# A change to a kernel

A Trainium2 kernel in raw Bass. Each change is traced through the code before it is run; then its result is given, and at the end why.

## The inputs

From the reference program:

~~~python
kernel_name = 'mk_gnn_preln_d2_gnn_r64_dba9a5'
~~~

The reference program's inputs, by name, type and shape:

~~~text
x: float32 [100000, 16]
src: int32 [50000]
dst: int32 [50000]
edge_attr_16: float32 [50000, 16]
edge_attr_8: float32 [50000, 8]
L0_gnn_W1: float32 [8, 64]
L0_gnn_b1: float32 [64]
L0_gnn_W2: float32 [64, 256]
L0_gnn_b2: float32 [256]
L0_gnn_root: float32 [16, 16]
L0_gnn_bias: float32 [16]
L0_gnn_ln_w: float32 [16]
L0_gnn_ln_b: float32 [16]
L1_gnn_W_msg: float32 [16, 256]
L1_gnn_b_msg: float32 [256]
L1_gnn_W_attn: float32 [16, 256]
L1_gnn_b_attn: float32 [256]
~~~

## The kernel

This version passes the check below. Parts that the changes do not touch are left out, as marked.

~~~python
from contextlib import ExitStack
import concourse.bass as bass
from concourse import mybir
F32 = mybir.dt.float32
I32 = mybir.dt.int32
BF16 = mybir.dt.bfloat16
ALU = mybir.AluOpType
ACT = mybir.ActivationFunctionType
X = mybir.AxisListType.X
N = 100000
E = 50000
C = 16
P = 125
T = E // P
CT = 8
CE = CT * P
NCH = T // CT
NP = N // P
NS = NP // NCH
W = C * C
HID = 64
K8 = 8
ENDS = 2 * T
EP = 100
EG = ENDS // EP
SPLITC = E // 8 // (NCH // 2)
NB = 10
NN = NP // NB
EPS = 1e-5
SKIP = float(1 << 20)
BIG = 3.0e38
LINKS1 = 52
STEPS = NCH * 4
class Chain:
    def __init__(self, sem):
        self.sem, self.count, self.loop = sem, 0, None
    def next(self):
        self.count += 1
        if self.loop is None:
            return self.count
        i, first, per = self.loop
        return i * per + (self.count - first * per)
    def enter(self, i, first, per):
        self.loop = (i, first, per)
        self.start = self.count
    def leave(self, times):
        per = self.loop[2]
        assert self.count - self.start == per, (self.count, self.start, per)
        self.count = self.start + times * per
        self.loop = None
def gnn_kernel(nc, x, src_cols, dst, dst_cols, ends, end_cols, ea16T, ea8T, W1, b1, W2, b2, root, bias, ln_w, ln_b,
               Wm, bm, Wa, ba, ident, fold, out, part=2):
    agg_tab = nc.dram_tensor("agg_tab", [N, C + 1], F32, kind="Internal").ap()
    ft_tab = nc.dram_tensor("ft_tab", [N, C], F32, kind="Internal").ap()
    x1_tab = nc.dram_tensor("x1_tab", [N, C], F32, kind="Internal").ap()
    stack_tab = nc.dram_tensor("stack_tab", [6 * C, E], BF16, kind="Internal").ap()
    flag_tab = nc.dram_tensor("flag_tab", [E], F32, kind="Internal").ap()
    with ExitStack() as ctx:
        def sb(name, shape, dt=F32):
            return ctx.enter_context(nc.sbuf_tensor(name, shape, dt))
        def sem(name):
            return ctx.enter_context(nc.semaphore(name))
        def sem2(name):
            return [sem(f"{name}_even"), sem(f"{name}_odd")]
        hb = sb("hb", [P, NP * C])
        ident_sb = sb("ident_sb", [128, 128])
# ... lines 67 to 82 left out
        live_e = sb("live_e", [128, ENDS])
        idx_e = sb("idx_e", [EP, EG], I32)
        bound0 = sb("bound0", [C + 1, ENDS])
        bound1 = sb("bound1", [128, 3, 2, ENDS])
        ARENA = 26000
        arena = sb("arena", [128, ARENA])
        place = [0]
        def carve(rows, cols, dt=F32):
            words = cols if dt != BF16 else cols // 2
            a = arena[0:rows, place[0]:place[0] + words]
            place[0] += words
            assert place[0] <= ARENA, place[0]
            return a if dt == F32 else a.bitcast(dt)
# ... lines 96 to 117 left out
        place[0] = 0
# ... lines 119 to 132 left out
        place[0] = base
# ... lines 134 to 140 left out
        place[0] = 0
        src1 = [carve(P, CT, I32) for _ in range(2)]
        rows1 = [carve(P, CT * C).rearrange("p (t c) -> p t c", c=C) for _ in range(2)]
        h1 = [carve(P, CT * C).rearrange("p (t c) -> p t c", c=C) for _ in range(2)]
        sq1 = carve(P, CT * C).rearrange("p (t c) -> p t c", c=C)
# ... lines 146 to 148 left out
        dsb = [carve(P, CE, I32) for _ in range(2)]
        dc1 = [carve(P, 2 * CT).rearrange("p (k t) -> p k t", k=2) for _ in range(2)]
        sc1 = [carve(P, CT, I32) for _ in range(2)]
        base1 = place[0]
        Sm = [carve(P, CT * P).rearrange("p (t e) -> p t e", t=CT) for _ in range(2)]
        Lm = [carve(P, CT * P).rearrange("p (t e) -> p t e", t=CT) for _ in range(2)]
        En = [carve(P, 4 * W).rearrange("p (t m w) -> p t m w", t=2, m=2) for _ in range(4)]
        Mx = [carve(128, 4 * P).rearrange("p (h e) -> p h e", h=2) for _ in range(2)]
        MT = [carve(P, 2 * W).rearrange("p (t w) -> p t w", t=2) for _ in range(2)]
        dd = [carve(P, 2 * W).rearrange("p (t w) -> p t w", t=2) for _ in range(2)]
        ex = [carve(P, 2 * W).rearrange("p (t w) -> p t w", t=2) for _ in range(2)]
        lnd = carve(P, 2 * W).rearrange("p (t w) -> p t w", t=2)
        Rd = [carve(P, 2 * W).rearrange("p (t w) -> p t w", t=2) for _ in range(2)]
        at = carve(P, 2 * W).rearrange("p (t w) -> p t w", t=2)
        wv = [carve(P, 2 * W).rearrange("p (t w) -> p t w", t=2) for _ in range(2)]
        vr = [carve(P, 2 * C).rearrange("p (t c) -> p t c", t=2) for _ in range(2)]
        fts = [carve(P, CT * C).rearrange("p (t c) -> p t c", t=CT) for _ in range(2)]
        top1, place[0] = place[0] - 2 * CT * C, base1
        bm_m, bm_x, bm_c, bm_w, bm_a, bm_r = (carve(128, 2 * ENDS).rearrange("p (h e) -> p h e", h=2) for _ in range(6))
        bm_nf, bm_sf = (carve(128, ENDS) for _ in range(2))
        end_ft = carve(EP, EG * C).rearrange("p (g c) -> p g c", g=EG)
        fin = [carve(P, NN * C) for _ in range(3)]
        assert place[0] <= top1
        bank = [ctx.enter_context(nc.psum_tensor(f"bank{i}", [128, 512], F32)) for i in range(8)]
        s_const = sem("s_const")
        s_dload = sem("s_dload")
# ... lines 175 to 216 left out
        l1_in = sem2("l1_in")
        l1_got = sem2("l1_got")
        l1_gate = sem("l1_gate")
        l1_ones = sem("l1_ones")
        l1_pre = sem("l1_pre")
        l1_A = sem("l1_A")
        l1_e = sem("l1_e")
        l1_T = sem("l1_T")
        l1_M = sem("l1_M")
        l1_MT = sem("l1_MT")
        l1_MTc = sem("l1_MTc")
        l1_B = sem("l1_B")
        l1_d = sem("l1_d")
        l1_ex = sem("l1_ex")
        l1_D = sem("l1_D")
        l1_ln = sem("l1_ln")
        l1_R = sem("l1_R")
        l1_w = sem("l1_w")
        l1_F = sem("l1_F")
        l1_Fc = sem("l1_Fc")
        l1_put = sem2("l1_put")
        b_d = sem("b_d")
        b_x = sem("b_x")
# ... lines 240 to 245 left out
        f_out = [sem(f"f_out{k}") for k in range(3)]
        def wait_pos(eng, s, value):
            if not (isinstance(value, int) and value <= 0):
                eng.wait_ge(s, value)
        def valid(i, k):
            return not isinstance(i, int) or 0 <= 8 * i + k < STEPS
        def run_slots(eng, slot):
            for k in range(8):
                slot(0, k)
            with eng.Fori(1, STEPS // 8) as i:
                for k in range(8):
                    slot(i, k)
            for k in range(4):
                slot(STEPS // 8, k)
        block = ctx.enter_context(nc.Block())
        def bcast_rows(ap, rows, cols):
            return ap.rearrange("(a n) -> a n", a=1).broadcast_to([rows, cols])
        x_part = x.rearrange("(p n) c -> p (n c)", p=P)
        @block.sync
        def _(sp):
# ... lines 266 to 288 left out
            def load(i, b):
                c = 2 * i + b
                if not (isinstance(i, int) and i == 0):
                    sp.wait_ge(l0_msg, c - 1)
                    sp.wait_ge(l0_seg, c - 1)
                sp.dma_start(src0[b], src_cols[:, bass.ds(c * CT, CT)]).then_inc(l0_in[b], 16)
                sp.dma_start(ea8[b], ea8T[:, bass.ds(c * CE, CE)]).then_inc(l0_in[b], 16)
                sp.dma_start(dstb[b], bcast_rows(dst[bass.ds(c * CE, CE)], P, CE)).then_inc(l0_in[b], 16)
                sp.dma_start(xin[b][:, CT:, :].rearrange("p t c -> p (t c)"),
                             x_part[:, bass.ds(c * NS * C, NS * C)]).then_inc(l0_in[b], 16)
                if b == 1:
                    if not (isinstance(i, int) and i == 0):
# ... lines 301 to 305 left out
            with sp.Fori(1, NCH // 2) as i:
                load(i, 0)
                load(i, 1)
            sp.wait_ge(l0_put[0], 128 * (NCH // 2))
            sp.wait_ge(l0_put[1], 128 * (NCH // 2))
            sp.wait_ge(l0_end, 16 * EG)
            sp.wait_ge(l0_rootc, NCH)
            sp.wait_ge(sp_out, 96 * (NCH // 2))
            for k in range(NB):
                if k >= 2:
# ... lines 316 to 322 left out
                return
            sp.wait_ge(n_x1, NB)
            sp.wait_ge(n_out, 16 * NB)
            def load1(i, b):
                c = 2 * i + b
                if not (isinstance(i, int) and i == 0):
                    sp.wait_ge(l1_F, 4 * (c - 1))
                sp.dma_start(src1[b], src_cols[:, bass.ds(c * CT, CT)]).then_inc(l1_in[b], 16)
                sp.dma_start(stk[b][0:6 * C, :], stack_tab[:, bass.ds(c * CE, CE)]).then_inc(l1_in[b], 16)
                sp.dma_start(flg[b], bcast_rows(flag_tab[bass.ds(c * CE, CE)], 128, CE)).then_inc(l1_in[b], 16)
                sp.dma_start(dsb[b], bcast_rows(dst[bass.ds(c * CE, CE)], P, CE)).then_inc(l1_in[b], 16)
            load1(0, 0)
            load1(0, 1)
            with sp.Fori(1, NCH // 2) as i:
                load1(i, 0)
                load1(i, 1)
            sp.wait_ge(l1_put[0], 128 * (NCH // 2))
            sp.wait_ge(l1_put[1], 128 * (NCH // 2))
            sp.wait_ge(b_put, 16 * EG)
            for k in range(NB + 2):
                if k < NB:
# ... lines 344 to 358 left out
            def gather(i, b):
                pool.wait_ge(l0_in[b], 64 * (i + 1))
                pool.sem_inc(l0_gate, 1)
                for t in range(CT):
                    pool.indirect_dma_start(out=xin[b][:, t, :], out_offset=None, in_=x,
                                            in_offset=bass.IndirectOffsetOnAxis(ap=src0[b][:, t:t + 1], axis=0)
                                            ).then_inc(l0_got[b], 16)
            def scatter(i, b):
                pool.wait_ge(l0_segc, 2 * i + b + 1)
                pool.sem_inc(l0_gate, 1)
                for t in range(CT):
                    pool.indirect_dma_start(out=agg_tab, out_offset=bass.IndirectOffsetOnAxis(ap=sc0[b][:, t:t + 1], axis=0),
                                            in_=segs[b][:, t, :], in_offset=None,
                                            bounds_check=N - 1, oob_is_err=False).then_inc(l0_put[b], 16)
# ... lines 373 to 395 left out
            def gather1(i, b):
                c = 2 * i + b
                pool.wait_ge(l1_in[b], 64 * (i + 1))
                if not (isinstance(i, int) and i == 0):
                    pool.wait_ge(l1_pre, c - 1)
                pool.sem_inc(l1_gate, 1)
                for t in range(CT):
                    pool.indirect_dma_start(out=rows1[b][:, t, :], out_offset=None, in_=x1_tab,
                                            in_offset=bass.IndirectOffsetOnAxis(ap=src1[b][:, t:t + 1], axis=0)
                                            ).then_inc(l1_got[b], 16)
            def scatter1(i, b):
                pool.wait_ge(l1_Fc, 2 * i + b + 1)
                pool.sem_inc(l1_gate, 1)
                for t in range(CT):
                    pool.indirect_dma_start(out=ft_tab, out_offset=bass.IndirectOffsetOnAxis(ap=sc1[b][:, t:t + 1], axis=0),
                                            in_=fts[b][:, t, :], in_offset=None,
                                            bounds_check=N - 1, oob_is_err=False).then_inc(l1_put[b], 16)
# ... lines 413 to 427 left out
        def _(pe):
            pe.wait_ge(s_const, 16 * 28)
            pe.wait_ge(s_ones, 1)
            def weights(i, b, s):
                c = 2 * i + b
                if not (isinstance(i, int) and i == 0 and b == 0 and s < 2):
                    pe.wait_ge(l0_prod, 4 * c + s - 1)
                for k in range(2):
                    t = 2 * s + k
                    ins = pe.matmul(bank[s % 2][0:P, k * W:(k + 1) * W], hid[b][:, t * P:(t + 1) * P], w2_sb[:, :],
                                    start=True, stop=True)
                ins.then_inc(l0_w, 1)
# ... lines 440 to 493 left out
            def edge_weights(i, k):
                b, s = (k % 8) // 4, k % 4
                n = 8 * i + k
                if s == 0:
                    if isinstance(i, int):
                        pe.wait_ge(l1_in[b], 64 * (n // 8 + 1))
                    else:
                        pe.wait_ge(l1_in[b], 64 * (i + k // 8 + 1))
                for t in range(2):
                    wait_pos(pe, l1_e, 2 * n + t - 1)
                    pe.matmul(bank[t][0:P, :], stk[b][:, (2 * s + t) * P:(2 * s + t + 1) * P], wstack[:, :],
                              start=True, stop=True).then_inc(l1_A, 1)
            def slot(i, k):
                if valid(i, k):
                    edge_weights(i, k)
                k -= 1
                if valid(i, k):
                    n = 8 * i + k
                    pe.wait_ge(l1_e, 2 * n + 2)
                    wait_pos(pe, l1_M, n)
                    for t in range(2):
                        for h in range(2):
                            ins = pe.transpose(bank[2][:, (2 * h + t) * P:(2 * h + t + 1) * P],
                                               En[k % 4][:, t, 1, h * 128:(h + 1) * 128], ident_sb[0:P, 0:P])
                    ins.then_inc(l1_T, 1)
                if valid(i, k - 1):
                    n, q, b, s = 8 * i + k - 1, (k - 1) % 2, ((k - 1) % 8) // 4, (k - 1) % 4
                    pe.wait_ge(l1_M, n + 1)
                    wait_pos(pe, l1_MTc, n)
                    for t in range(2):
                        for h in range(2):
                            ins = pe.transpose(bank[3][0:P, (2 * t + h) * 128:(2 * t + h + 1) * 128],
                                               Mx[q][:, h, t * P:(t + 1) * P], ident_sb[:, :])
                    ins.then_inc(l1_MT, 1)
                    pe.wait_ge(l1_MTc, n + 1)
                    wait_pos(pe, l1_d, n)
                    if s == 0:
                        wait_pos(pe, l1_Fc, (n // 4 if isinstance(n, int) else 2 * i + (k - 1) // 4) - 1)
                    for t in range(2):
                        tt = 2 * s + t
                        pe.matmul(bank[4][0:P, t * W:(t + 1) * W], Lm[b][:, tt, :], MT[q][:, t, :], start=True, stop=True)
                        for h in range(2):
                            ins = pe.matmul(bank[7][:, b * 96 + h * 16 + 2 * tt:b * 96 + h * 16 + 2 * tt + 2],
                                            MT[q][:, t, h * 128:(h + 1) * 128], Lm[b][:, tt, 0:P:P - 1],
                                            start=True, stop=True)
                    ins.then_inc(l1_B, 1)
                if valid(i, k - 2):
                    n, q, b, s = 8 * i + k - 2, k % 2, ((k - 2) % 8) // 4, (k - 2) % 4
                    pe.wait_ge(l1_ex, n + 1)
                    wait_pos(pe, l1_ln, n)
                    for t in range(2):
                        tt = 2 * s + t
                        pe.matmul(bank[5][0:P, t * W:(t + 1) * W], Sm[b][:, tt, :], ex[q][:, t, :], start=True, stop=True)
                        for h in range(2):
                            ins = pe.matmul(bank[7][:, b * 96 + 32 + h * 16 + 2 * tt:b * 96 + 32 + h * 16 + 2 * tt + 2],
                                            ex[q][:, t, h * 128:(h + 1) * 128], Sm[b][:, tt, 0:P:P - 1],
                                            start=True, stop=True)
                    ins.then_inc(l1_D, 1)
                if valid(i, k - 3):
                    n, q, b, s = 8 * i + k - 3, (k - 3) % 2, ((k - 3) % 8) // 4, (k - 3) % 4
                    pe.wait_ge(l1_w, n + 1)
                    for t in range(2):
                        tt = 2 * s + t
                        pe.matmul(bank[6][0:P, b * 128 + tt * C:b * 128 + (tt + 1) * C], Sm[b][:, tt, :], vr[q][:, t, :],
                                  start=True, stop=True)
                        for h in range(2):
                            ins = pe.matmul(bank[7][:, b * 96 + 64 + h * 16 + 2 * tt:b * 96 + 64 + h * 16 + 2 * tt + 2],
                                            wv[q][:, t, h * 128:(h + 1) * 128], Sm[b][:, tt, 0:P:P - 1],
                                            start=True, stop=True)
                    ins.then_inc(l1_F, 1)
            run_slots(pe, slot)
            pe.wait_ge(b_q, 1)
            for g in range(EG):
                for h in range(2):
                    ins = pe.matmul(bank[0][0:EP, g * C:(g + 1) * C], bm_a[:, h, g * EP:(g + 1) * EP], fold_sb[:, :],
# ... lines 569 to 571 left out
        def _(act):
# ... lines 573 to 589 left out
            def chunk(i, b):
# ... lines 591 to 602 left out
                nc.scalar.activation(hT, bank[4][:, 0:256].rearrange("p (g e) -> p g e", g=2)[:, :, 0:P],
                                     ACT.Copy).then_inc(l0_htc, 1)
                act.wait_ge(l0_root, c + 1)
                nc.scalar.activation(rr[:, bass.ds(c * NS * C, NS * C)], bank[5][0:P, 0:NS * C],
                                     ACT.Copy).then_inc(l0_rootc, 1)
                act.wait_ge(l0_seg, c + 1)
                if not (isinstance(i, int) and i == 0):
                    act.wait_ge(l0_put[b], 128 * i)
                nc.scalar.activation(bound0[:, bass.ds(c * 2 * CT, 2 * CT)], bank[7][0:C + 1, 0:2 * CT], ACT.Copy)
                nc.scalar.activation(segs[b].rearrange("p t c -> p (t c)"), bank[6][0:P, 0:CT * (C + 1)],
                                     ACT.Copy).then_inc(l0_segc, 1)
                if b == 1:
                    act.wait_ge(sp_done, i + 1)
                    for j, k in enumerate((0, 0, 1, 1, 0, 2)):
                        act.dma_start(stack_tab[j * C:(j + 1) * C, :].rearrange("c (b n) -> (c b) n", b=8)
                                      [:, bass.ds(i * SPLITC, SPLITC)], spb[:, k, :]).then_inc(sp_out, 16)
            chunk(0, 0)
            chunk(0, 1)
# ... lines 621 to 624 left out
            nc.scalar.activation(end_seg.rearrange("p g c -> p (g c)"), bank[6][0:EP, 0:EG * (C + 1)],
                                 ACT.Copy).then_inc(l0_runc, 1)
            for k in range(NB):
                act.wait_ge(n_sq, k + 1)
# ... lines 629 to 641 left out
                act.wait_ge(n_out, 16 * (NB + 1))
            if part == 1:
                return
            def slot(i, k):
                if valid(i, k - 1):
                    n, q = 8 * i + k - 1, (k - 1) % 2
                    act.wait_ge(l1_MT, n + 1)
                    wait_pos(act, l1_B, n - 1)
                    nc.scalar.activation(MT[q], bank[3][0:P, :].rearrange("p (t w) -> p t w", t=2),
                                         ACT.Copy).then_inc(l1_MTc, 1)
                if valid(i, k - 2):
                    n, q = 8 * i + k - 2, k % 2
                    act.wait_ge(l1_d, n + 1)
                    wait_pos(act, l1_w, n - 1)
                    nc.scalar.activation(ex[q], dd[q], ACT.Exp).then_inc(l1_ex, 1)
                    act.wait_ge(l1_D, n + 1)
                    nc.scalar.activation(lnd, bank[5][0:P, :].rearrange("p (t w) -> p t w", t=2),
                                         ACT.Ln).then_inc(l1_ln, 1)
                    act.wait_ge(l1_ln, n + 1)
                    nc.scalar.activation(Rd[q], lnd, ACT.Exp, scale=-1.0).then_inc(l1_R, 1)
                if valid(i, k - 3) and (k - 3) % 4 == 3:
                    b = ((k - 3) % 8) // 4
                    c = 2 * i + (k - 3) // 4
                    act.wait_ge(l1_F, 4 * c + 4)
                    wait_pos(act, l1_put[b], 128 * (i + (k - 3) // 8))
                    nc.scalar.activation(bound1[:, :, :, bass.ds(c * 2 * CT, 2 * CT)],
                                         bank[7][:, b * 96:(b + 1) * 96].rearrange("p (m h e) -> p m h e", m=3, h=2),
                                         ACT.Copy)
                    nc.scalar.activation(fts[b].rearrange("p t c -> p (t c)"), bank[6][0:P, b * 128:(b + 1) * 128],
                                         ACT.Copy).then_inc(l1_Fc, 1)
            run_slots(act, slot)
            act.wait_ge(b_d, 1)
            nc.scalar.activation(bm_c[:, :, :], bm_c[:, :, :], ACT.Exp).then_inc(b_x, 1)
            nc.scalar.activation(bm_w[:, :, :], bm_w[:, :, :], ACT.Exp).then_inc(b_x, 1)
            act.wait_ge(b_f, 1)
            nc.scalar.activation(end_ft.rearrange("p g c -> p (g c)"), bank[0][0:EP, 0:EG * C],
                                 ACT.Copy).then_inc(b_fc, 1)
        @block.vector
        def _(dve):
            ch = Chain(s_dve)
            V = nc.vector
            def link(ins):
                ins.then_inc(s_dve, 1)
                dve.wait_ge(s_dve, ch.next())
            def rstd(y, v, t, total):
                link(V.tensor_scalar(v, total, 1.0 / C, EPS, ALU.mult, ALU.add))
                link(V.tensor_scalar(y.bitcast(I32), v.bitcast(I32), -0.5, 1597463007.0, ALU.mult, ALU.add))
                for _ in range(3):
                    link(V.scalar_tensor_tensor(t, y, -0.5, v, ALU.mult, ALU.mult))
                    link(V.tensor_tensor(t, t, y, ALU.mult))
                    link(V.scalar_tensor_tensor(y, t, 1.5, y, ALU.add, ALU.mult))
            def wide(a, rows):
                return a.rearrange("p (n a) -> p n a", a=1).broadcast_to([P, rows, C])
# ... lines 695 to 733 left out
            R = CT + NS
            def layernorm(xi, b_c):
                tot, v, y, t = (st[:, k, :] for k in range(4))
                link(V.tensor_reduce(tot, xi, X, ALU.add))
                link(V.tensor_scalar(tot, tot, -1.0 / C, None, ALU.mult))
                link(V.tensor_tensor(xi, xi, wide(tot, R), ALU.add))
                link(V.tensor_tensor(sq, xi, xi, ALU.mult))
                link(V.tensor_reduce(tot, sq, X, ALU.add))
                rstd(y, v, t, tot)
                link(V.tensor_tensor(sq, xi, wide(y, R), ALU.mult))
# ... lines 744 to 789 left out
            ch.leave(NCH // 2 - 1)
            dve.wait_ge(l0_segc, NCH)
            link(V.tensor_tensor(bound0[:, :], bound0[:, :], live_e[0:C + 1, :], ALU.mult))
            V.tensor_tensor_scan(bound0[:, :], same_e[0:C + 1, :], bound0[:, :], 0.0, ALU.mult, ALU.add
                                 ).then_inc(l0_run, 1)
            for k in range(NB):
# ... lines 796 to 804 left out
                link(V.tensor_scalar(tot, tot, -1.0 / C, None, ALU.mult))
                V.tensor_tensor(nt, nt, wide(tot, NN), ALU.add).then_inc(n_sq, 1)
                dve.wait_ge(n_sqd, k + 1)
                link(V.tensor_reduce(tot, nq, X, ALU.add))
# ... lines 809 to 814 left out
                V.tensor_tensor(z, nt, hb[:, k * NN * C:(k + 1) * NN * C].rearrange("p (n c) -> p n c", c=C),
                                ALU.add).then_inc(n_z, 1)
                dve.wait_ge(n_z, k + 1)
            if part == 1:
# ... lines 819 to 823 left out
            def prelude(i, b):
                c = 2 * i + b
                xi = rows1[b]
                dve.wait_ge(l1_got[b], 128 * (i + 1))
                tot, v, y, t = (st1[:, j, :] for j in range(4))
                link(V.tensor_reduce(tot, xi, X, ALU.add))
                link(V.tensor_scalar(tot, tot, -1.0 / C, None, ALU.mult))
                link(V.tensor_tensor(xi, xi, wide(tot, CT), ALU.add))
                link(V.tensor_tensor(sq1, xi, xi, ALU.mult))
                link(V.tensor_reduce(tot, sq1, X, ALU.add))
                rstd(y, v, t, tot)
                link(V.tensor_tensor(sq1, xi, wide(y, CT), ALU.mult))
                V.tensor_scalar(h1[b], sq1, 0.0, None, ALU.max)
                link(V.tensor_copy(dc1[b], col_f[:, bass.ds(c, 1), :, :].rearrange("p a k t -> p (a k) t")))
                wait_pos(dve, l1_F, 4 * (c - 1))
                wait_pos(dve, l1_put[b], 128 * i)
                V.tensor_copy(sc1[b], col_i[:, bass.ds(c, 1), :].rearrange("p a t -> p (a t)"))
                for t in range(CT):
                    d = dsb[b][:, t * P:(t + 1) * P]
                    V.tensor_scalar(Sm[b][:, t, :], d, dc1[b][:, 0, t:t + 1], None, ALU.is_equal)
                    ins = V.tensor_scalar(Lm[b][:, t, :], d, dc1[b][:, 0, t:t + 1], dc1[b][:, 1, t:t + 1],
                                          ALU.is_equal, ALU.mult)
                ins.then_inc(l1_pre, 1)
                dve.wait_ge(l1_pre, c + 1)
            def slot(i, k):
                if valid(i, k) and k % 4 == 0:
                    if isinstance(i, int):
                        prelude((2 * i + k // 4) // 2, k // 4)
                    else:
                        prelude(i, k // 4)
                if valid(i, k):
                    n, b, s = 8 * i + k, k // 4, k % 4
                    for t in range(2):
                        dve.wait_ge(l1_A, 2 * n + t + 1)
                        V.tensor_tensor(En[k % 4][:, t, :, :].rearrange("p m (i o) -> p m i o", o=C),
                                        bank[t][0:P, :].rearrange("p (m i o) -> p m i o", m=2, o=C),
                                        h1[b][:, 2 * s + t, :].rearrange("p (m i o) -> p m i o", m=1, o=1)
                                        .broadcast_to([P, 2, C, C]), ALU.mult).then_inc(l1_e, 1)
                if valid(i, k - 1):
                    n, b, s, q = 8 * i + k - 1, ((k - 1) % 8) // 4, (k - 1) % 4, (k - 1) % 2
                    dve.wait_ge(l1_T, n + 1)
                    wait_pos(dve, l1_MT, n - 1)
                    for h in range(2):
                        ins = V.tensor_tensor_scan(Mx[q][:, h, :], flg[b][:, 2 * s * P:(2 * s + 2) * P],
                                                   bank[2][:, h * 2 * P:(h + 1) * 2 * P], 0.0, ALU.min, ALU.max)
                    ins.then_inc(l1_M, 1)
                if valid(i, k - 2):
                    n, q = 8 * i + k - 2, k % 2
                    dve.wait_ge(l1_B, n + 1)
                    wait_pos(dve, l1_ex, n - 1)
                    V.tensor_tensor(dd[q], En[(k - 2) % 4][:, :, 1, :],
                                    bank[4][0:P, :].rearrange("p (t w) -> p t w", t=2), ALU.subtract).then_inc(l1_d, 1)
                if valid(i, k - 3):
                    n, q = 8 * i + k - 3, (k - 3) % 2
                    dve.wait_ge(l1_R, n + 1)
                    wait_pos(dve, l1_F, n - 1)
                    link(V.tensor_tensor(at, ex[q], Rd[q], ALU.mult))
                    link(V.tensor_tensor(wv[q], at, En[(k - 3) % 4][:, :, 0, :], ALU.mult))
                    V.tensor_reduce(vr[q], wv[q].rearrange("p t (i o) -> p t o i", i=C), X, ALU.add).then_inc(l1_w, 1)
            for k in range(8):
                slot(0, k)
            with dve.Fori(1, STEPS // 8) as i:
                ch.enter(i, 1, LINKS1)
                for k in range(8):
                    slot(i, k)
            ch.leave(STEPS // 8 - 1)
            for k in range(4):
                slot(STEPS // 8, k)
            dve.wait_ge(l1_Fc, NCH)
            V.tensor_scalar(bm_nf, live_e[:, :], 2.0, -1.0, ALU.mult, ALU.add)
            link(V.tensor_scalar(bm_sf, same_e[:, :], 2.0, -1.0, ALU.mult, ALU.add))
# ... lines 895 to 914 left out
            for k in range(NB):
                dve.wait_ge(f_in[k % 3], 16 * (k // 3 + 1))
                V.tensor_tensor(fin[k % 3], fin[k % 3], hb[:, k * NN * C:(k + 1) * NN * C], ALU.add).then_inc(f_sum, 1)
_OUTS = [((N, C), 'float32')]
PART = 2
def kernel(**inputs):
# ... lines 921 to 928 left out
    sent = {
# ... lines 930 to 937 left out
        "fold": _np.tile(_np.eye(C, dtype=_np.float32), (8, 1)),
    }
    arrays, args = {}, []
    for name, value in sent.items():
        value = _np.ascontiguousarray(value)
        arrays[f"in_{name}_dram"] = value
        args.append(nc.dram_tensor(f"in_{name}_dram", value.shape, _mybir.dt.from_np(value.dtype),
                                   kind="ExternalInput").ap())
    for i, (shape, dtype) in enumerate(_OUTS):
        args.append(nc.dram_tensor(f"out_{i}_dram", shape, _mybir.dt.from_np(_np.dtype(dtype)),
# ... lines 948 to 952 left out
~~~

## The check

Each version is built for the chip and then run in the instruction-level simulator with its race detector on. The run must end, and the outputs must be finite and agree with the reference within bounds. A version can fail by a data race, a semaphore race, a deadlock, NaN or inf, wrong values, a read of memory that it has not written, or a refusal by the build. The simulator fills memory that was never written with NaN and refuses most reads of bytes that still belong to an earlier tile.

## Change 1, to the kernel above

~~~diff
--- before.py
+++ after.py
@@ -55,6 +55,7 @@
     x1_tab = nc.dram_tensor("x1_tab", [N, C], F32, kind="Internal").ap()
     stack_tab = nc.dram_tensor("stack_tab", [6 * C, E], BF16, kind="Internal").ap()
     flag_tab = nc.dram_tensor("flag_tab", [E], F32, kind="Internal").ap()
+    row_tab = nc.dram_tensor("row_tab", [4, T, 2, W], F32, kind="Internal").ap()
     with ExitStack() as ctx:
         def sb(name, shape, dt=F32):
             return ctx.enter_context(nc.sbuf_tensor(name, shape, dt))
@@ -83,8 +84,7 @@
         live_e = sb("live_e", [128, ENDS])
         idx_e = sb("idx_e", [EP, EG], I32)
         bound0 = sb("bound0", [C + 1, ENDS])
-        bound1 = sb("bound1", [128, 3, 2, ENDS])
-        ARENA = 26000
+        ARENA = 27400
         arena = sb("arena", [128, ARENA])
         place = [0]
         def carve(rows, cols, dt=F32):
@@ -152,23 +152,30 @@
         base1 = place[0]
         Sm = [carve(P, CT * P).rearrange("p (t e) -> p t e", t=CT) for _ in range(2)]
         Lm = [carve(P, CT * P).rearrange("p (t e) -> p t e", t=CT) for _ in range(2)]
-        En = [carve(P, 4 * W).rearrange("p (t m w) -> p t m w", t=2, m=2) for _ in range(4)]
+        En = [carve(P, 4 * W).rearrange("p (t m w) -> p t m w", t=2, m=2) for _ in range(8)]
         Mx = [carve(128, 4 * P).rearrange("p (h e) -> p h e", h=2) for _ in range(2)]
         MT = [carve(P, 2 * W).rearrange("p (t w) -> p t w", t=2) for _ in range(2)]
         dd = [carve(P, 2 * W).rearrange("p (t w) -> p t w", t=2) for _ in range(2)]
         ex = [carve(P, 2 * W).rearrange("p (t w) -> p t w", t=2) for _ in range(2)]
-        lnd = carve(P, 2 * W).rearrange("p (t w) -> p t w", t=2)
+        lnd = [carve(P, 2 * W).rearrange("p (t w) -> p t w", t=2) for _ in range(2)]
         Rd = [carve(P, 2 * W).rearrange("p (t w) -> p t w", t=2) for _ in range(2)]
         at = carve(P, 2 * W).rearrange("p (t w) -> p t w", t=2)
         wv = [carve(P, 2 * W).rearrange("p (t w) -> p t w", t=2) for _ in range(2)]
+        arow = [carve(2, 2 * W) for _ in range(2)]
         vr = [carve(P, 2 * C).rearrange("p (t c) -> p t c", t=2) for _ in range(2)]
         fts = [carve(P, CT * C).rearrange("p (t c) -> p t c", t=CT) for _ in range(2)]
         top1, place[0] = place[0] - 2 * CT * C, base1
-        bm_m, bm_x, bm_c, bm_w, bm_a, bm_r = (carve(128, 2 * ENDS).rearrange("p (h e) -> p h e", h=2) for _ in range(6))
+        rows4 = [carve(EP, EG * W).rearrange("p (g w) -> p g w", g=EG) for _ in range(4)]
+        bound1 = carve(128, 6 * ENDS).rearrange("p (m h e) -> p m h e", m=3, h=2)
+        bm_r = carve(128, 2 * ENDS).rearrange("p (h e) -> p h e", h=2)
         bm_nf, bm_sf = (carve(128, ENDS) for _ in range(2))
         end_ft = carve(EP, EG * C).rearrange("p (g c) -> p g c", g=EG)
+        assert place[0] <= top1
+        place[0] = base1
+        bm_m, bm_x, bm_c, bm_w, bm_a = (carve(128, 2 * ENDS).rearrange("p (h e) -> p h e", h=2) for _ in range(5))
+        assert place[0] <= base1 + 4 * EG * W
+        place[0] = base1
         fin = [carve(P, NN * C) for _ in range(3)]
-        assert place[0] <= top1
         bank = [ctx.enter_context(nc.psum_tensor(f"bank{i}", [128, 512], F32)) for i in range(8)]
         s_const = sem("s_const")
         s_dload = sem("s_dload")
@@ -217,6 +224,7 @@
         l1_in = sem2("l1_in")
         l1_got = sem2("l1_got")
         l1_gate = sem("l1_gate")
+        l1_sp = sem("l1_sp")
         l1_ones = sem("l1_ones")
         l1_pre = sem("l1_pre")
         l1_A = sem("l1_A")
@@ -233,6 +241,16 @@
         l1_R = sem("l1_R")
         l1_w = sem("l1_w")
         l1_F = sem("l1_F")
+        l1_S = sem("l1_S")
+        l1_L = sem("l1_L")
+        l1_ac = sem("l1_ac")
+        l1_rowd = sem2("l1_rowd")
+        l1_rowl = sem2("l1_rowl")
+        l1_rowa = sem2("l1_rowa")
+        b_in = sem("b_in")
+        b_row = sem("b_row")
+        b_T = sem("b_T")
+        b_Tc = sem("b_Tc")
         l1_Fc = sem("l1_Fc")
         l1_put = sem2("l1_put")
         b_d = sem("b_d")
@@ -249,14 +267,23 @@
                 eng.wait_ge(s, value)
         def valid(i, k):
             return not isinstance(i, int) or 0 <= 8 * i + k < STEPS
-        def run_slots(eng, slot):
+        def run_slots(eng, slot, chain=None, links=0):
+            turns = STEPS // 8
             for k in range(8):
                 slot(0, k)
-            with eng.Fori(1, STEPS // 8) as i:
+            with eng.Fori(1, turns - 1) as i:
+                if chain:
+                    chain.enter(i, 1, links)
                 for k in range(8):
                     slot(i, k)
-            for k in range(4):
-                slot(STEPS // 8, k)
+            if chain:
+                chain.leave(turns - 2)
+            for k in range(8):
+                slot(turns - 1, k)
+            for k in range(5):
+                slot(turns, k)
+        def both(a):
+            return a.rearrange("p (t w) -> p t w", t=2)
         block = ctx.enter_context(nc.Block())
         def bcast_rows(ap, rows, cols):
             return ap.rearrange("(a n) -> a n", a=1).broadcast_to([rows, cols])
@@ -323,19 +350,47 @@
                 return
             sp.wait_ge(n_x1, NB)
             sp.wait_ge(n_out, 16 * NB)
-            def load1(i, b):
-                c = 2 * i + b
-                if not (isinstance(i, int) and i == 0):
-                    sp.wait_ge(l1_F, 4 * (c - 1))
+            def load1(i, k):
+                c, b = 2 * i + k // 4, (k % 8) // 4
+                wait_pos(sp, l1_A, 8 * (c - 1))
+                sp.sem_inc(l1_sp, 1)
+                wait_pos(sp, l1_M, 4 * (c - 1))
+                sp.sem_inc(l1_sp, 1)
                 sp.dma_start(src1[b], src_cols[:, bass.ds(c * CT, CT)]).then_inc(l1_in[b], 16)
                 sp.dma_start(stk[b][0:6 * C, :], stack_tab[:, bass.ds(c * CE, CE)]).then_inc(l1_in[b], 16)
                 sp.dma_start(flg[b], bcast_rows(flag_tab[bass.ds(c * CE, CE)], 128, CE)).then_inc(l1_in[b], 16)
                 sp.dma_start(dsb[b], bcast_rows(dst[bass.ds(c * CE, CE)], P, CE)).then_inc(l1_in[b], 16)
+            def rows_of(m, i, k):
+                return row_tab[m, bass.ds(16 * i + 2 * k, 2), :, :].rearrange("t q w -> q t w")
+            def slot(i, k):
+                if k % 4 == 1 and valid(i, k + 3):
+                    load1(i, k + 3)
+                if valid(i, k - 3):
+                    n, q = 8 * i + k - 3, (k - 3) % 2
+                    sp.wait_ge(l1_d, n + 1)
+                    sp.sem_inc(l1_sp, 1)
+                    sp.dma_start(rows_of(0, i, k - 3), En[(k - 3) % 8][0:P:P - 1, :, 1, :]).then_inc(l1_rowd[q], 16)
+                    sp.dma_start(rows_of(1, i, k - 3), dd[q][0:P:P - 1, :, :]).then_inc(l1_rowd[q], 16)
+                if valid(i, k - 4):
+                    n, q = 8 * i + k - 4, k % 2
+                    sp.wait_ge(l1_ln, n + 1)
+                    sp.sem_inc(l1_sp, 1)
+                    sp.dma_start(rows_of(2, i, k - 4), lnd[q][0:P:P - 1, :, :]).then_inc(l1_rowl[q], 16)
+                if valid(i, k - 5):
+                    n, q = 8 * i + k - 5, (k - 5) % 2
+                    sp.wait_ge(l1_ac, n + 1)
+                    sp.sem_inc(l1_sp, 1)
+                    sp.dma_start(rows_of(3, i, k - 5), both(arow[q])).then_inc(l1_rowa[q], 16)
             load1(0, 0)
-            load1(0, 1)
-            with sp.Fori(1, NCH // 2) as i:
-                load1(i, 0)
-                load1(i, 1)
+            run_slots(sp, slot)
+            for q in range(2):
+                sp.wait_ge(l1_rowd[q], 16 * STEPS)
+                sp.wait_ge(l1_rowl[q], 8 * STEPS)
+                sp.wait_ge(l1_rowa[q], 8 * STEPS)
+            sp.wait_ge(l1_F, STEPS)
+            for m in range(4):
+                sp.dma_start(rows4[m], row_tab[m, :, :, :].rearrange("t q w -> (t q) w")
+                             .rearrange("(g p) w -> p g w", p=EP)).then_inc(b_in, 16)
             sp.wait_ge(l1_put[0], 128 * (NCH // 2))
             sp.wait_ge(l1_put[1], 128 * (NCH // 2))
             sp.wait_ge(b_put, 16 * EG)
@@ -506,18 +561,25 @@
             def slot(i, k):
                 if valid(i, k):
                     edge_weights(i, k)
-                k -= 1
-                if valid(i, k):
-                    n = 8 * i + k
+                if valid(i, k - 4):
+                    n, q, b, s = 8 * i + k - 4, k % 2, ((k - 4) % 8) // 4, k % 4
+                    pe.wait_ge(l1_ex, n + 1)
+                    wait_pos(pe, l1_ln, n)
+                    for t in range(2):
+                        ins = pe.matmul(bank[5][0:P, t * W:(t + 1) * W], Sm[b][:, 2 * s + t, :], ex[q][:, t, :],
+                                        start=True, stop=True)
+                    ins.then_inc(l1_D, 1)
+                if valid(i, k - 1):
+                    n = 8 * i + k - 1
                     pe.wait_ge(l1_e, 2 * n + 2)
                     wait_pos(pe, l1_M, n)
                     for t in range(2):
                         for h in range(2):
                             ins = pe.transpose(bank[2][:, (2 * h + t) * P:(2 * h + t + 1) * P],
-                                               En[k % 4][:, t, 1, h * 128:(h + 1) * 128], ident_sb[0:P, 0:P])
+                                               En[(k - 1) % 8][:, t, 1, h * 128:(h + 1) * 128], ident_sb[0:P, 0:P])
                     ins.then_inc(l1_T, 1)
-                if valid(i, k - 1):
-                    n, q, b, s = 8 * i + k - 1, (k - 1) % 2, ((k - 1) % 8) // 4, (k - 1) % 4
+                if valid(i, k - 2):
+                    n, q = 8 * i + k - 2, k % 2
                     pe.wait_ge(l1_M, n + 1)
                     wait_pos(pe, l1_MTc, n)
                     for t in range(2):
@@ -525,43 +587,40 @@
                             ins = pe.transpose(bank[3][0:P, (2 * t + h) * 128:(2 * t + h + 1) * 128],
                                                Mx[q][:, h, t * P:(t + 1) * P], ident_sb[:, :])
                     ins.then_inc(l1_MT, 1)
-                    pe.wait_ge(l1_MTc, n + 1)
-                    wait_pos(pe, l1_d, n)
+                if valid(i, k - 5):
+                    n, q, b, s = 8 * i + k - 5, (k - 5) % 2, ((k - 5) % 8) // 4, (k - 5) % 4
+                    pe.wait_ge(l1_w, n + 1)
+                    wait_pos(pe, l1_ac, n)
                     if s == 0:
-                        wait_pos(pe, l1_Fc, (n // 4 if isinstance(n, int) else 2 * i + (k - 1) // 4) - 1)
-                    for t in range(2):
-                        tt = 2 * s + t
-                        pe.matmul(bank[4][0:P, t * W:(t + 1) * W], Lm[b][:, tt, :], MT[q][:, t, :], start=True, stop=True)
-                        for h in range(2):
-                            ins = pe.matmul(bank[7][:, b * 96 + h * 16 + 2 * tt:b * 96 + h * 16 + 2 * tt + 2],
-                                            MT[q][:, t, h * 128:(h + 1) * 128], Lm[b][:, tt, 0:P:P - 1],
-                                            start=True, stop=True)
-                    ins.then_inc(l1_B, 1)
-                if valid(i, k - 2):
-                    n, q, b, s = 8 * i + k - 2, k % 2, ((k - 2) % 8) // 4, (k - 2) % 4
-                    pe.wait_ge(l1_ex, n + 1)
-                    wait_pos(pe, l1_ln, n)
-                    for t in range(2):
-                        tt = 2 * s + t
-                        pe.matmul(bank[5][0:P, t * W:(t + 1) * W], Sm[b][:, tt, :], ex[q][:, t, :], start=True, stop=True)
-                        for h in range(2):
-                            ins = pe.matmul(bank[7][:, b * 96 + 32 + h * 16 + 2 * tt:b * 96 + 32 + h * 16 + 2 * tt + 2],
-                                            ex[q][:, t, h * 128:(h + 1) * 128], Sm[b][:, tt, 0:P:P - 1],
-                                            start=True, stop=True)
-                    ins.then_inc(l1_D, 1)
-                if valid(i, k - 3):
-                    n, q, b, s = 8 * i + k - 3, (k - 3) % 2, ((k - 3) % 8) // 4, (k - 3) % 4
-                    pe.wait_ge(l1_w, n + 1)
+                        wait_pos(pe, l1_Fc, 2 * i + (k - 5) // 4 - 1)
                     for t in range(2):
                         tt = 2 * s + t
                         pe.matmul(bank[6][0:P, b * 128 + tt * C:b * 128 + (tt + 1) * C], Sm[b][:, tt, :], vr[q][:, t, :],
                                   start=True, stop=True)
-                        for h in range(2):
-                            ins = pe.matmul(bank[7][:, b * 96 + 64 + h * 16 + 2 * tt:b * 96 + 64 + h * 16 + 2 * tt + 2],
-                                            wv[q][:, t, h * 128:(h + 1) * 128], Sm[b][:, tt, 0:P:P - 1],
-                                            start=True, stop=True)
+                        ins = pe.matmul(bank[7][0:2, t * W:(t + 1) * W], Sm[b][:, tt, 0:P:P - 1], wv[q][:, t, :],
+                                        start=True, stop=True)
                     ins.then_inc(l1_F, 1)
+                if valid(i, k - 2):
+                    n, q, b, s = 8 * i + k - 2, k % 2, ((k - 2) % 8) // 4, (k - 2) % 4
+                    pe.wait_ge(l1_MTc, n + 1)
+                    wait_pos(pe, l1_d, n)
+                    if s == 0:
+                        pe.wait_ge(l1_L, 2 * i + (k - 2) // 4 + 1)
+                    for t in range(2):
+                        ins = pe.matmul(bank[4][0:P, t * W:(t + 1) * W], Lm[b][:, 2 * s + t, :], MT[q][:, t, :],
+                                        start=True, stop=True)
+                    ins.then_inc(l1_B, 1)
             run_slots(pe, slot)
+            pe.wait_ge(b_row, 2)
+            pe.wait_ge(l1_Fc, NCH)
+            for j in range(12):
+                m, h, r = j // 4, j // 2 % 2, j % 2
+                if j >= 8:
+                    pe.wait_ge(b_Tc, j - 7)
+                for g in range(4):
+                    ins = pe.transpose(bank[j % 8][:, g * EP:(g + 1) * EP],
+                                       rows4[(0, 2, 3)[m]][:, 4 * r + g, h * 128:(h + 1) * 128], ident_sb[0:EP, 0:EP])
+                ins.then_inc(b_T, 1)
             pe.wait_ge(b_q, 1)
             for g in range(EG):
                 for h in range(2):
@@ -642,34 +701,54 @@
                 act.wait_ge(n_out, 16 * (NB + 1))
             if part == 1:
                 return
+            act.preload_act_table_set("natural_log_exp_and_others")
             def slot(i, k):
-                if valid(i, k - 1):
-                    n, q = 8 * i + k - 1, (k - 1) % 2
+                if k == 0:
+                    act.preload_act_table_set("natural_log_exp_and_others")
+                if valid(i, k - 4):
+                    n, q = 8 * i + k - 4, k % 2
+                    act.wait_ge(l1_D, n + 1)
+                    wait_pos(act, l1_rowl[q], 8 * (n - k % 2))
+                    wait_pos(act, l1_w, n - 1)
+                    nc.scalar.activation(lnd[q], both(bank[5][0:P, :]), ACT.Ln).then_inc(l1_ln, 1)
+                    act.wait_ge(l1_ln, n + 1)
+                    nc.scalar.activation(Rd[q], lnd[q], ACT.Exp, scale=-1.0).then_inc(l1_R, 1)
+                if valid(i, k - 2):
+                    n, q = 8 * i + k - 2, k % 2
                     act.wait_ge(l1_MT, n + 1)
                     wait_pos(act, l1_B, n - 1)
-                    nc.scalar.activation(MT[q], bank[3][0:P, :].rearrange("p (t w) -> p t w", t=2),
-                                         ACT.Copy).then_inc(l1_MTc, 1)
+                    nc.scalar.activation(MT[q], both(bank[3][0:P, :]), ACT.Copy).then_inc(l1_MTc, 1)
+                if k % 4 == 1 and valid(i, k - 1):
+                    b, c = (k % 8) // 4, 2 * i + k // 4
+                    act.wait_ge(l1_S, c + 1)
+                    wait_pos(act, l1_B, 4 * (c - 1))
+                    for t in range(CT):
+                        ins = nc.scalar.activation(Lm[b][:, t, :], Sm[b][:, t, :], ACT.Copy,
+                                                   scale=dc1[b][:, 1, t:t + 1])
+                    ins.then_inc(l1_L, 1)
+                if valid(i, k - 5):
+                    n, q = 8 * i + k - 5, (k - 5) % 2
+                    act.wait_ge(l1_F, n + 1)
+                    wait_pos(act, l1_rowa[q], 8 * (n - (k - 5) % 2))
+                    nc.scalar.activation(arow[q], bank[7][0:2, :], ACT.Copy).then_inc(l1_ac, 1)
+                    if (k - 5) % 4 == 3:
+                        b, c = ((k - 5) % 8) // 4, 2 * i + (k - 5) // 4
+                        wait_pos(act, l1_put[b], 128 * (i + (k - 5) // 8))
+                        nc.scalar.activation(fts[b].rearrange("p t c -> p (t c)"), bank[6][0:P, b * 128:(b + 1) * 128],
+                                             ACT.Copy).then_inc(l1_Fc, 1)
                 if valid(i, k - 2):
                     n, q = 8 * i + k - 2, k % 2
                     act.wait_ge(l1_d, n + 1)
                     wait_pos(act, l1_w, n - 1)
                     nc.scalar.activation(ex[q], dd[q], ACT.Exp).then_inc(l1_ex, 1)
-                    act.wait_ge(l1_D, n + 1)
-                    nc.scalar.activation(lnd, bank[5][0:P, :].rearrange("p (t w) -> p t w", t=2),
-                                         ACT.Ln).then_inc(l1_ln, 1)
-                    act.wait_ge(l1_ln, n + 1)
-                    nc.scalar.activation(Rd[q], lnd, ACT.Exp, scale=-1.0).then_inc(l1_R, 1)
-                if valid(i, k - 3) and (k - 3) % 4 == 3:
-                    b = ((k - 3) % 8) // 4
-                    c = 2 * i + (k - 3) // 4
-                    act.wait_ge(l1_F, 4 * c + 4)
-                    wait_pos(act, l1_put[b], 128 * (i + (k - 3) // 8))
-                    nc.scalar.activation(bound1[:, :, :, bass.ds(c * 2 * CT, 2 * CT)],
-                                         bank[7][:, b * 96:(b + 1) * 96].rearrange("p (m h e) -> p m h e", m=3, h=2),
-                                         ACT.Copy)
-                    nc.scalar.activation(fts[b].rearrange("p t c -> p (t c)"), bank[6][0:P, b * 128:(b + 1) * 128],
-                                         ACT.Copy).then_inc(l1_Fc, 1)
             run_slots(act, slot)
+            act.wait_ge(b_in, 64)
+            nc.scalar.activation(rows4[2], rows4[2], ACT.Exp).then_inc(b_row, 1)
+            for j in range(12):
+                m, h, r = j // 4, j // 2 % 2, j % 2
+                act.wait_ge(b_T, j + 1)
+                nc.scalar.activation(bound1[:, m, h, r * 4 * EP:(r + 1) * 4 * EP], bank[j % 8][:, 0:4 * EP],
+                                     ACT.Copy).then_inc(b_Tc, 1)
             act.wait_ge(b_d, 1)
             nc.scalar.activation(bm_c[:, :, :], bm_c[:, :, :], ACT.Exp).then_inc(b_x, 1)
             nc.scalar.activation(bm_w[:, :, :], bm_w[:, :, :], ACT.Exp).then_inc(b_x, 1)
@@ -833,32 +912,31 @@
                 link(V.tensor_reduce(tot, sq1, X, ALU.add))
                 rstd(y, v, t, tot)
                 link(V.tensor_tensor(sq1, xi, wide(y, CT), ALU.mult))
-                V.tensor_scalar(h1[b], sq1, 0.0, None, ALU.max)
+                wait_pos(dve, l1_L, c - 1)
+                V.tensor_scalar(h1[b], sq1, 0.0, None, ALU.max).then_inc(l1_pre, 1)
                 link(V.tensor_copy(dc1[b], col_f[:, bass.ds(c, 1), :, :].rearrange("p a k t -> p (a k) t")))
+            def same_segment(i, b):
+                c = 2 * i + b
                 wait_pos(dve, l1_F, 4 * (c - 1))
                 wait_pos(dve, l1_put[b], 128 * i)
                 V.tensor_copy(sc1[b], col_i[:, bass.ds(c, 1), :].rearrange("p a t -> p (a t)"))
-                for t in range(CT):
-                    d = dsb[b][:, t * P:(t + 1) * P]
-                    V.tensor_scalar(Sm[b][:, t, :], d, dc1[b][:, 0, t:t + 1], None, ALU.is_equal)
-                    ins = V.tensor_scalar(Lm[b][:, t, :], d, dc1[b][:, 0, t:t + 1], dc1[b][:, 1, t:t + 1],
-                                          ALU.is_equal, ALU.mult)
-                ins.then_inc(l1_pre, 1)
-                dve.wait_ge(l1_pre, c + 1)
+                V.tensor_tensor(Sm[b], dsb[b].rearrange("p (t e) -> p t e", e=P),
+                                dc1[b][:, 0, :].rearrange("p (t a) -> p t a", a=1).broadcast_to([P, CT, P]),
+                                ALU.is_equal).then_inc(l1_S, 1)
             def slot(i, k):
                 if valid(i, k) and k % 4 == 0:
-                    if isinstance(i, int):
-                        prelude((2 * i + k // 4) // 2, k // 4)
-                    else:
-                        prelude(i, k // 4)
+                    prelude(i, k // 4)
                 if valid(i, k):
                     n, b, s = 8 * i + k, k // 4, k % 4
+                    wait_pos(dve, l1_rowd[k % 2], 16 * (n - 6 - k % 2))
                     for t in range(2):
                         dve.wait_ge(l1_A, 2 * n + t + 1)
-                        V.tensor_tensor(En[k % 4][:, t, :, :].rearrange("p m (i o) -> p m i o", o=C),
+                        V.tensor_tensor(En[k % 8][:, t, :, :].rearrange("p m (i o) -> p m i o", o=C),
                                         bank[t][0:P, :].rearrange("p (m i o) -> p m i o", m=2, o=C),
                                         h1[b][:, 2 * s + t, :].rearrange("p (m i o) -> p m i o", m=1, o=1)
                                         .broadcast_to([P, 2, C, C]), ALU.mult).then_inc(l1_e, 1)
+                if valid(i, k) and k % 4 == 1:
+                    same_segment(i, k // 4)
                 if valid(i, k - 1):
                     n, b, s, q = 8 * i + k - 1, ((k - 1) % 8) // 4, (k - 1) % 4, (k - 1) % 2
                     dve.wait_ge(l1_T, n + 1)
@@ -867,28 +945,24 @@
                         ins = V.tensor_tensor_scan(Mx[q][:, h, :], flg[b][:, 2 * s * P:(2 * s + 2) * P],
                                                    bank[2][:, h * 2 * P:(h + 1) * 2 * P], 0.0, ALU.min, ALU.max)
                     ins.then_inc(l1_M, 1)
+                if valid(i, k - 4):
+                    n, q = 8 * i + k - 4, k % 2
+                    dve.wait_ge(l1_R, n + 1)
+                    wait_pos(dve, l1_F, n - 1)
+                    link(V.tensor_tensor(at, ex[q], Rd[q], ALU.mult))
+                    link(V.tensor_tensor(wv[q], at, En[(k - 4) % 8][:, :, 0, :], ALU.mult))
+                    V.tensor_reduce(vr[q], wv[q].rearrange("p t (i o) -> p t o i", i=C), X, ALU.add).then_inc(l1_w, 1)
                 if valid(i, k - 2):
                     n, q = 8 * i + k - 2, k % 2
                     dve.wait_ge(l1_B, n + 1)
                     wait_pos(dve, l1_ex, n - 1)
-                    V.tensor_tensor(dd[q], En[(k - 2) % 4][:, :, 1, :],
-                                    bank[4][0:P, :].rearrange("p (t w) -> p t w", t=2), ALU.subtract).then_inc(l1_d, 1)
-                if valid(i, k - 3):
-                    n, q = 8 * i + k - 3, (k - 3) % 2
-                    dve.wait_ge(l1_R, n + 1)
-                    wait_pos(dve, l1_F, n - 1)
-                    link(V.tensor_tensor(at, ex[q], Rd[q], ALU.mult))
-                    link(V.tensor_tensor(wv[q], at, En[(k - 3) % 4][:, :, 0, :], ALU.mult))
-                    V.tensor_reduce(vr[q], wv[q].rearrange("p t (i o) -> p t o i", i=C), X, ALU.add).then_inc(l1_w, 1)
-            for k in range(8):
-                slot(0, k)
-            with dve.Fori(1, STEPS // 8) as i:
-                ch.enter(i, 1, LINKS1)
-                for k in range(8):
-                    slot(i, k)
-            ch.leave(STEPS // 8 - 1)
-            for k in range(4):
-                slot(STEPS // 8, k)
+                    wait_pos(dve, l1_rowd[q], 16 * (n - k % 2))
+                    V.tensor_tensor(dd[q], En[(k - 2) % 8][:, :, 1, :], both(bank[4][0:P, :]),
+                                    ALU.subtract).then_inc(l1_d, 1)
+            run_slots(dve, slot, ch, LINKS1)
+            dve.wait_ge(b_in, 64)
+            V.tensor_tensor(rows4[0], rows4[0], rows4[1], ALU.subtract).then_inc(b_row, 1)
+            dve.wait_ge(b_Tc, 12)
             dve.wait_ge(l1_Fc, NCH)
             V.tensor_scalar(bm_nf, live_e[:, :], 2.0, -1.0, ALU.mult, ALU.add)
             link(V.tensor_scalar(bm_sf, same_e[:, :], 2.0, -1.0, ALU.mult, ALU.add))
~~~

### Trace

1. Hunks in order.
 - `row_tab` is a new DRAM table. `bound1` moves into the arena, which grows to 27400.
 - `En` goes from 4 to 8 buffers and `lnd` to 2. `arow`, `rows4` and new semaphores are added.
 - `run_slots` is peeled at the end and gets 5 tail slots.
 - SP gets load thresholds on `l1_A` and `l1_M`, and stores boundary rows.
 - PE reorders its stages and uses bank 7 as `[0:2, 512]`. Twelve groups of four transposes follow the loop.
 - ACT preloads a table set, builds `Lm`, and copies `arow`, `fts` and `bound1`.
 - DVE splits the prelude, builds `Sm` in one instruction, and moves the w stage to k-4.

2. Trip counts. T=400, NCH=50, STEPS=200, turns=25. Slots run for i=0, 1..23 and 24, then (25, 0..4). The deepest stage, k-5, reaches 200+4-5=199. `chain.leave(turns - 2)` = 23 matches the 23 loop trips.
 Links per prelude: 5 + 11 (rstd) + 1 + 1 = 18. Two preludes give 36, and 8 slots × 2 give 16. The total is 52 = `LINKS1`.

3. Space in words.
 - From base1 to the end of `vr`: Sm and Lm 4000, En 8192, Mx 1000, five pairs (MT, dd, ex, lnd, Rd) 5120, at 512, wv 1024, arow 1024, vr 64. That is 20936, or 21192 with `fts`.
 - Below base1 the printed carves give 2704. The elided ones (stk, flg, st1) come to about 3032 if shaped as their uses show. The sum is about 26928, or 107712 bytes, against 27400 words, or 109600. Those declarations are left out, so this is close but supported.
 - Overall SBUF falls by 4800-1400 words.
 - Epilogue overlay: 8192+4800+1600+1600+128 = 16320 ≤ 20936, and bm_* is 8000 ≤ 8192.

4. Does `En[k % 8]` get overwritten while SP is storing it? Two DMAs per step give 32 per step per parity. Steps of parity q through n-8 total 16(n-6-q), which is the wait `16 * (n - 6 - k % 2)`. At n=8 it is 32 and at n=9 it is 32, both right.
 Can increments of a later step fill the count? The Trainium skill's DMA page warns of that for shared semaphores. `dd[q]` of step n waits for `16 * (n - k % 2)`, everything of its parity before it, so one step per semaphore is in flight and the count is always full.
 `lnd` and `arow` give 16 per step, and 8(n-q) is likewise the full sum. The final values are 3200, 1600 and 1600, matching SP's waits.

5. Other row stores. `rows_of` addresses t=2n..2n+1, q and w. Partitions 0 and 124 come from dim 0 in `[0:P:P - 1, ...]`, which is legal. `l1_d` orders both En and dd before the store. The `arow` matmul puts two stationary columns on partitions 0:2.

6. Loads. Chunk c waits `l1_A` ≥ 8(c-1) and `l1_M` ≥ 4(c-1). For c=2 that is 8 and 4, so chunk 0's stk and flg reads have finished. The dsb read in `same_segment` precedes chunk c-2's last scan on DVE, a strict FIFO. The src1 reads are covered because an A of a later step needs En, then h1, then `l1_got`. The last load is c=49 at slot (24,1), and (24,5) is invalid.

7. Prelude hazards. h1 lost its `wait_ge(l1_pre, c + 1)`. The linked dc1 copy issues after it and is waited on, and DVE is FIFO, so h1 is complete before En. dc1 is read by ACT for chunk c-2, and `wait_pos(dve, l1_L, c - 1)` stands before its rewrite.
 Sm is rewritten after `l1_F` ≥ 4(c-1), which comes after every D and F of c-2, and ACT's Lm build precedes those through `l1_L`. Lm is rewritten after `l1_B` ≥ 4(c-1). D and F need no direct `l1_S` wait, since B waits on `l1_L`, and d, ex and w follow B.

8. Deadlock, middle slot m.
 - PE: A(m), D(m-4), T(m-1), MT(m-2), F(m-5), B(m-2).
 - ACT: ln/R(m-4), MTc(m-2), L, ac(m-5), ex(m-2).
 - DVE: En(m), S, M(m-1), w(m-4), d(m-2).
 - D needs ex(m-4) of slot m-2. F needs w(m-5) and ac(m-6) of slot m-1. MT needs M(m-2) of slot m-1. MTc needs MT of this slot, with F and B behind it.
 - d needs B in this slot, and B needs MTc of this slot, which ACT reaches after R. ex(m-2) needs d and w(m-4), and w needs R, earlier in ACT's slot. d also needs the rows of m-4, which SP stores in slot m-1.
 - L at slot 4c+1 needs S of that slot, and S needs F(4c-5) of PE slot 4c. No cycle appears.
 - Pool's loop order is left out. The put of chunk c-2 is now needed at DVE slot 4c+1 instead of 4c, and its Fc is at ACT slot 4c.

9. PSUM pairs. Bank 0/1 is ordered by `l1_e`, 2 by `l1_M`, 3 by `l1_MTc`, 4 by `l1_d`, 5 by `l1_ln` and 7 by `l1_ac`.
 Bank 6 needs care. F(4c) writes one half while ACT's Fc(c-1) reads the other. F(4c) waits w(4c), `l1_ac` ≥ 4c and `l1_Fc` ≥ c-1. ac(4c-1) is issued just before Fc(c-1), so nothing strictly orders F(4c) after that read. The bytes are disjoint (128-column halves), but the PSUM page warns that one bank × quadrant collides whatever the columns.
 Does it meet in time? After Fc's turn comes, PE still has B(4c+2), A, D, T and MT(4c+3) before F(4c), and w(4c) is three 512-element DVE operations after R. Fc is one 128-column copy whose put threshold `same_segment` had already met. The overlap stays possible in principle but needs an unusual schedule.

10. Epilogue. rows4 loads come after all stores and `l1_F` ≥ 200; fts lies outside the overlay.
 `(t q)` with g=8, p=100 matches column 2t+q, so transposes (m, h, r) land in `bound1[:, m, h, r*400..]`. rows4[0]-rows4[1] = En-(En-L) = L, and exp(ln) recovers the sum, both within rounding.
 Banks 0-3 are reused behind `b_Tc` ≥ j-7, and bm_* is written only after `b_Tc` ≥ 12. PE waits `b_row` ≥ 2 and `l1_Fc` ≥ 50.

11. Operands. `Sm` compares int32 with fp32 below 2^24, exact in the fp32 ALU. ScalarE's scale may be a [P,1] pointer. Ln, Exp and Copy fit the preloaded set.

12. Weighing. Counts, thresholds, layout and overlay all close. The riskiest new access is the DMA read of En and dd under DVE's rewrite, closed by `wait_pos(dve, l1_rowd[q], 16 * (n - k % 2))`. The remaining doubt is the bank 6 half-sharing: it would count as a race only if the detector judges by bank order instead of bytes or actual overlap. A pass is the forecast.

Verdict before the run: it passes the check (chance of passing: 72 in 100).

### Result

The version failed with a data race.

~~~text
PsumBankConflict: PSUM bank conflict (core 0): PE WRITE(bank6) and the earlier Activation READ(bank6) both use PSUM bank 6, partitions 0-31, and nothing orders them: the earlier instruction is Activation instruction #1931 and engine PE is only synchronized with Activation instructions through #1930.
Prior Instruction I-3076 : ACT Activation wait:S[l1_put_even]>=3072 out=[dt.float32@arena_set+26672:[[27400, 125], [1, 128]]] in=[dt.float32@bank6_set:[[512, 125], [1, 128]], 0, 1, 0] func=ActivationFunctionType.Copy  update:S[l1_Fc]++1
Current Instruction I-2304 :  PE Matmult wait:S[l1_Fc]>=48 out=[dt.float32@bank6_set+128:[[512, 125], [1, 16]]] in=[dt.float32@arena_set+26608:[[27400, 125], [1, 16]], dt.float32@arena_set+6736:[[27400, 125], [1, 125]]] start_tensor_calc=True stop_tensor_calc=True tile_size=(128, 128) tile_position=(0, 0) 
~~~

## Trying a fix

Step 9 found this fault. The PE write at `bank6_set+128` is F(196) of chunk 49, waiting `l1_Fc` ≥ 48; Activation #1931 is chunk 48's `fts` copy, which raises it to 49. Activation #1930 is ac(195). The chunk's first F needs `l1_Fc` ≥ c, not c - 1.

~~~diff
--- before.py
+++ after.py
@@ -593,5 +593,5 @@
                     wait_pos(pe, l1_ac, n)
                     if s == 0:
-                        wait_pos(pe, l1_Fc, 2 * i + (k - 5) // 4 - 1)
+                        wait_pos(pe, l1_Fc, 2 * i + (k - 5) // 4)
                     for t in range(2):
                         tt = 2 * s + t
~~~

At F(4c) the threshold c now counts the `fts` copy of chunk c - 1, so both halves of bank 6 are idle; chunk 0 skips the wait. That copy needs only F(4c-1) and puts that `same_segment` already awaited, so no cycle follows. The other banks each wait for their previous reader. The remaining risk is the epilogue, which rests on left-out lines and may not have been reached before the failure. Chance of passing: 85 in 100.

The patched version passed the check.

The run passed, so the pair in bank 6 is ordered through the last chunk and no hidden fault showed in the epilogue; the patched version was not run on a chip. The patch cures the fault and gives up the overlap of chunk 49's first F with the previous `fts` copy. "needs only F(4c-1) and puts" is too narrow: `ac` ahead of that copy also waits `l1_rowa`, which `l1_ac` already covers.

## Why change 1 failed

The rule that decides is from the Trainium skill's PSUM page: two engines on one bank × quadrant collide even at disjoint columns, so the two halves of bank 6 need an order.

Before the change, B(4c+2) stood ahead of F(4c) in the PE slot, and its `pe.wait_ge(l1_MTc, n + 1)` needed an ACT copy queued behind the `fts` copy. A chip would be harmed whenever the two overlap in time.

The trace in hindsight. Step 9 stated the missing order and cited the rule on disjoint columns, then weighed likely timing. Step 12 made the outcome depend on whether the detector judges by "bytes or actual overlap". The check fails a version for a data race, so a missing order should have weighed far more in the forecast.

Following ACT's queue settles it. In slot 4c+4 the order is MTc(4c+2), ac(4c-1), the `fts` copy, then ex(4c+2). PE's waits up to F(4c) in slot 4c+5 reach at most MTc(4c+2), ex(4c+1), R(4c) through w(4c), and ac(4c-1), all ahead of the copy. For earlier chunks the next chunk's gather, if Pool issues it after the scatter, likely adds the order; Pool's loop is left out. At chunk 49 no later chunk remains to do so.

Step 12's "all close" contradicts step 9. The space sum of step 3 agrees with the printed offset 26672 for `fts[0]`.

To carry over. When stages are reordered on two engines, find for each PSUM bank × quadrant that two engines touch, disjoint columns included, the wait, direct or through other instructions, that orders each access against the other engine's, at the last chunk too. A pair with no such order is a failure however unlikely the overlap looks.
